# A change to a kernel

A Trainium2 kernel in Tile for eight cores. Each change is traced through the code before it is run; then its result is given, and at the end why.

## The inputs

From the reference program:

~~~python
kernel_name = 'mk_flamingo_gated_d1_seqx_r8_ee8ec2'
~~~

The reference program's inputs, by name, type and shape, before any split over the cores:

~~~text
x: bfloat16 [32, 128, 128]
ctx_1024: bfloat16 [32, 128, 128]
g_xattn: bfloat16 [1]
g_ffn: bfloat16 [1]
L0_xattn_Wqkv: bfloat16 [128, 384]
L0_xattn_bqkv: bfloat16 [384]
L0_xattn_Wqkv_aux: bfloat16 [128, 384]
L0_xattn_bqkv_aux: bfloat16 [384]
L0_xattn_Wo: bfloat16 [128, 128]
L0_xattn_bo: bfloat16 [128]
L0_xattn_g: bfloat16 [16]
L0_ffn_gate_w: bfloat16 [64, 128]
L0_ffn_gate_bias: bfloat16 [64]
L0_ffn_We_gate: bfloat16 [64, 128, 64]
L0_ffn_We_up: bfloat16 [64, 128, 64]
L0_ffn_We_down: bfloat16 [64, 64, 128]
L0_ffn_Ws_gate: bfloat16 [128, 64]
L0_ffn_Ws_up: bfloat16 [128, 64]
L0_ffn_Ws_down: bfloat16 [64, 128]
~~~

## The kernel

This version passes the check below.

~~~python
from contextlib import ExitStack
import concourse.bass as bass
import concourse.tile as tile
from concourse import mybir
from concourse.kernels.custom_comms.operand import get_peer_info
from concourse.libnrt import ArmIdentity
ACT = mybir.ActivationFunctionType
ALU = mybir.AluOpType
AX = mybir.AxisListType
ENG = mybir.EngineType
F32 = mybir.dt.float32
BF = mybir.dt.bfloat16
I32 = mybir.dt.int32
NB = 4
H = 16
DH = 8
D = 128
E = 64
NP = 32
NH = 2
HB = NB // NH
SCALE = 1.0 / (DH ** 0.5)
def input_shard_spec():
    c = ("core_a", "core_b", "hbm")
    return {"x": (c, None, None), "ctx_1024": (c, None, None)}
def _root_of(arm, n):
    want = arm.logical - arm.logical % 8
    base = int(arm) - int(arm) % 8
    for k in range(base, base + 8):
        a = ArmIdentity(k, n=n)
        if a.logical == want:
            return a
    raise AssertionError
def kernel(tc: tile.TileContext, ins: dict, outs: list) -> None:
    nc = tc.nc
    out = outs[0]
    ctx = ExitStack()
    with ctx:
        ctx.enter_context(nc.allow_low_precision(reason="bf16 operands"))
        cst = ctx.enter_context(tc.sbuf_pool(name="cst", bufs=1))
        wrk = ctx.enter_context(tc.sbuf_pool(name="wrk", bufs=2))
        moe = ctx.enter_context(tc.sbuf_pool(name="moe", bufs=6))
        dram = ctx.enter_context(tc.tile_pool(name="dram", bufs=1, space=bass.MemoryType.DRAM))
        pbig = ctx.enter_context(tc.psum_pool(name="pbig", bufs=3))
        pm = ctx.enter_context(tc.psum_pool(name="pm", bufs=2))
        def big(dt=F32, n=512):
            return pbig.tile([128, 2, n], dt, name="big", tag="big")
        def misc(shape, dt=F32):
            return pm.tile(shape, dt, name="misc", tag="m")
        x_sb = cst.tile([128, NH, 2, D], BF, name="x_sb")
        c_sb = cst.tile([128, NH, 2, D], BF, name="c_sb")
        wq = cst.tile([128, 384], BF, name="wq")
        wa = cst.tile([128, 384], BF, name="wa")
        bcol = cst.tile([128, 2, 2], BF, name="bcol")
        bv = cst.tile([128, 2, D], BF, name="bv")
        bo = cst.tile([128, D], BF, name="bo")
        wo = cst.tile([128, D], BF, name="wo")
        gw = cst.tile([64, D], BF, name="gw")
        gb = cst.tile([128, E], BF, name="gb")
        gh = cst.tile([128, H], BF, name="gh")
        gx = cst.tile([128, 2], BF, name="gx")
        wg = cst.tile([128, E + 2, 64], BF, name="wg")
        wu = cst.tile([128, E + 2, 64], BF, name="wu")
        wd = cst.tile([128, NP + 1, D], BF, name="wd")
        def tok(ap):
            return ap.rearrange("b t d -> (b t) d").rearrange("(h p i) d -> p h (i d)", h=NH, i=2)
        def flat(t, h):
            return t[:, h].rearrange("p i d -> p (i d)")
        xin, cin = tok(ins["x"][:, :, :]), tok(ins["ctx_1024"][:, :, :])
        nc.sync.dma_start(out=flat(x_sb, 0), in_=xin[:, 0])
        nc.scalar.dma_start(out=c_sb[:].rearrange("p h i d -> p h (i d)"), in_=cin)
        nc.sync.dma_start(out=wq[:], in_=ins["L0_xattn_Wqkv"][:, :])
        nc.scalar.dma_start(out=wa[:], in_=ins["L0_xattn_Wqkv_aux"][:, :])
        for s, n in enumerate(("L0_xattn_bqkv", "L0_xattn_bqkv_aux")):
            nc.sync.dma_start(out=bcol[:, s, :], in_=ins[n][0:256].rearrange("(c p) -> p c", p=128))
        nc.sync.dma_start(out=gh[:], in_=ins["L0_xattn_g"][None, :].to_broadcast([128, H]))
        nc.sync.dma_start(out=flat(x_sb, 1), in_=xin[:, 1])
        nc.sync.dma_start(out=gx[:, 0:1], in_=ins["g_xattn"][None, :].to_broadcast([128, 1]))
        nc.sync.dma_start(out=gx[:, 1:2], in_=ins["g_ffn"][None, :].to_broadcast([128, 1]))
        for s, n in enumerate(("L0_xattn_bqkv", "L0_xattn_bqkv_aux")):
            nc.sync.dma_start(out=bv[:, s, :], in_=ins[n][256:384][None, :].to_broadcast([128, D]))
        nc.sync.dma_start(out=gw[:], in_=ins["L0_ffn_gate_w"][:, :])
        nc.sync.dma_start(out=bo[:], in_=ins["L0_xattn_bo"][None, :].to_broadcast([128, D]))
        nc.sync.dma_start(out=wo[:], in_=ins["L0_xattn_Wo"][:, :])
        nc.sync.dma_start(out=gb[:], in_=ins["L0_ffn_gate_bias"][None, :].to_broadcast([128, E]))
        nc.sync.dma_start(out=wg[:, E, :], in_=ins["L0_ffn_Ws_gate"][:, :])
        nc.sync.dma_start(out=wu[:, E, :], in_=ins["L0_ffn_Ws_up"][:, :])
        nc.sync.dma_start(out=wd[0:64, NP, :], in_=ins["L0_ffn_Ws_down"][:, :])
        for q in range(4):
            es = slice(q * 16, (q + 1) * 16)
            ps = slice(q * 8, (q + 1) * 8)
            nc.sync.dma_start(out=wg[:, es, :], in_=ins["L0_ffn_We_gate"][es, :, :].rearrange("e h f -> h e f"))
            nc.sync.dma_start(out=wu[:, es, :], in_=ins["L0_ffn_We_up"][es, :, :].rearrange("e h f -> h e f"))
            nc.sync.dma_start(out=wd[:, ps, :],
                              in_=ins["L0_ffn_We_down"][es, :, :].rearrange("(p two) f h -> (two f) p h", two=2))
        identb = cst.tile([128, 128], BF, name="identb")
        identf = cst.tile([128, 128], F32, name="identf")
        nc.vector.memset(identb[:], 0.0)
        mhalf = cst.tile([128, 2], F32, name="mhalf")
        nc.vector.memset(mhalf[:], -0.5)
        nc.gpsimd.affine_select(out=identb[:], in_=identb[:], compare_op=ALU.not_equal, fill=1.0, base=0,
                                pattern=[[-1, 128]], channel_multiplier=1)
        pidx = cst.tile([128, 1], I32, name="pidx")
        nc.gpsimd.iota(pidx[:], pattern=[[0, 1]], base=0, channel_multiplier=1)
        nc.gpsimd.memset(wg[:, E + 1, :], 0.0)
        nc.gpsimd.memset(wu[:, E + 1, :], 0.0)
        nc.gpsimd.memset(wd[64:128, NP, :], 0.0)
        jidx = cst.tile([128, 1], I32, name="jidx")
        jf = cst.tile([128, 1], F32, name="jf")
        jm = cst.tile([128, 4], BF, name="jm")
        warm = cst.tile([128, 1], F32, name="warm")
        nc.scalar.activation(warm[:], mhalf[:, 0:1], ACT.Exp)
        xnT = cst.tile([128, NB, 128], BF, name="xnT")
        cT = cst.tile([128, NB, 128], BF, name="cT")
        qbd = cst.tile([128, NB, 4, 128], BF, name="qbd")
        kT = cst.tile([128, 2, NB, 128], BF, name="kT")
        vau = cst.tile([128, 2, NB, H, DH + 1], BF, name="vau")
        xb = cst.tile([128, NH, 2, D], F32, name="xb")
        x1 = cst.tile([128, NH, 2, D], F32, name="x1")
        xhT = cst.tile([128, NH, 2, 128], BF, name="xhT")
        cwb = cst.tile([128, NH, NP, 256], BF, name="cwb")
        fin = cst.tile([128, NH, 2, D], BF, name="fin")
        every = cst.tile([128, 8, NH, 256], BF, name="every")
        for s in range(2):
            nc.vector.memset(vau[:, s, :, :, DH], 1.0)
        bcf = cst.tile([128, 2, 2], F32, name="bcf")
        gt = cst.tile([128, H], F32, name="gt")
        gate = cst.tile([128, 2, H], F32, name="gate")
        tg = cst.tile([128, 2], F32, name="tg")
        def ln_stats(src):
            st = wrk.tile([128, 2, 6], F32, name="st", tag="st")
            mv = wrk.tile([128, 2, 2], F32, name="mv", tag="mv")
            ve = wrk.tile([128, 2], F32, name="ve", tag="ve")
            rs = wrk.tile([128, 2], F32, name="rs", tag="rs")
            for i in range(2):
                nc.vector.bn_stats(st[:, i, :], src[:, i, :])
            for i in range(2):
                nc.vector.bn_aggr(mv[:, i, :], st[:, i, :])
            nc.vector.tensor_scalar(ve[:], mv[:, :, 1], 1e-5, None, op0=ALU.add)
            nc.gpsimd.tensor_tensor(rs[:], ve[:], mhalf[:], op=ALU.pow)
            return mv, rs
        def ln_apply(src, dst, mv, rs):
            for i in range(2):
                nc.vector.tensor_scalar(dst[:, i, :], src[:, i, :], mv[:, i, 0:1], rs[:, i:i + 1],
                                        op0=ALU.subtract, op1=ALU.mult)
        def t2(ap):
            return ap.rearrange("p (b t) -> p b t", b=HB)
        def evac_t(engine, dst, pt, h):
            o = dst[:, 2 * h:2 * h + 2, :].rearrange("d b (i p) -> d i b p", i=2)
            engine(o, pt[:].rearrange("d i (b p) -> d i b p", b=2))
        def project_v(sidx, src, w, h, pv):
            for b in range(HB):
                nc.tensor.matmul(pv[:, b * 128:(b + 1) * 128], lhsT=src[:, 2 * h + b, :], rhs=w[:, 256:384],
                                 start=True, stop=True)
        def evac_v(sidx, h, pv):
            nc.vector.tensor_tensor(vau[:, sidx, 2 * h:2 * h + 2, :, 0:DH],
                                    pv.rearrange("p (b h d) -> p b h d", b=HB, h=H),
                                    gate[:, sidx, :].unsqueeze(1).unsqueeze(3).to_broadcast([128, HB, H, DH]), op=ALU.mult)
        def ctx_kv(h):
            bs = slice(2 * h, 2 * h + 2)
            pt = misc([128, 2, 128], BF)
            for i in range(2):
                nc.tensor.transpose(pt[:, i, :], c_sb[:, h, i, :], identb[:])
            evac_t(nc.scalar.copy, cT, pt, h)
            ps = big()
            nc.tensor.matmul(ps[:, 0, 0:256], lhsT=wa[:, 128:256], rhs=cT[:, bs, :], start=True, stop=True)
            project_v(1, cT, wa, h, ps[:, 1, 0:256])
            return ps
        def ctx_k(h, ps):
            nc.scalar.activation(kT[:, 1, 2 * h:2 * h + 2, :], t2(ps[:, 0, 0:256]), ACT.Identity, bias=bcf[:, 1, 1:2])
        def x_T(h, xn):
            pt = misc([128, 2, 128], BF)
            for i in range(2):
                nc.tensor.transpose(pt[:, i, :], xn[:, i, :], identb[:])
            evac_t(nc.vector.tensor_copy, xnT, pt, h)
        def x_q(h):
            bs = slice(2 * h, 2 * h + 2)
            ps = big()
            nc.tensor.matmul(ps[:, 0, 0:256], lhsT=wq[:, 0:128], rhs=xnT[:, bs, :], start=True, stop=True)
            nc.tensor.matmul(ps[:, 1, 0:256], lhsT=wq[:, 128:256], rhs=xnT[:, bs, :], start=True, stop=True)
            qT = wrk.tile([128, 2, 128], BF, name="qT", tag="qT")
            nc.vector.tensor_scalar(qT[:], t2(ps[:, 0, 0:256]), bcf[:, 0, 0:1], None, op0=ALU.add)
            for b in range(2):
                nc.vector.tensor_tensor(qbd[:, 2 * h + b], qT[:, b].unsqueeze(1).to_broadcast([128, 4, 128]),
                                        jm[:].unsqueeze(2).to_broadcast([128, 4, 128]), op=ALU.mult)
            return ps
        def x_k(h, ps):
            o, i = kT[:, 0, 2 * h:2 * h + 2, :], t2(ps[:, 1, 0:256])
            if h == 0:
                nc.scalar.activation(o, i, ACT.Identity, bias=bcf[:, 0, 1:2])
            else:
                nc.vector.tensor_scalar(o, i, bcf[:, 0, 1:2], None, op0=ALU.add)
        def x_v(h):
            pv = misc([128, 256])
            project_v(0, xnT, wq, h, pv[:])
            evac_v(0, h, pv[:])
        dsv = cst.tile([128, NB, 2 * H], F32, name="dsv")
        atT = {}
        def attention(b):
            h, k2 = divmod(b, HB)
            if k2 == 0:
                atT[h] = wrk.tile([128, 2, 128], BF, name="atT", tag="atT")
            o = misc([128, 2, H, DH + 1])
            for s in (1, 0):
                for c in range(2):
                    ps = big()
                    for k in range(2):
                        i = c * 2 + k
                        r = slice(32 * i, 32 * i + 32)
                        nc.tensor.matmul(ps[:, k, :], lhsT=kT[r, s, b, :], rhs=qbd[r, b, :, :], start=True, stop=True)
                    e = moe.tile([128, 8, 128], BF, name="e", tag="e")
                    nc.scalar.activation(e[:], ps[:].rearrange("p a n -> p (a n)"), ACT.Exp)
                    for hh in range(8):
                        hd = c * 8 + hh
                        nc.tensor.matmul(o[:, s, hd, :], lhsT=e[:, hh, :], rhs=vau[:, s, b, hd, :], start=True, stop=True)
            combine(b, o)
        def combine(b, o):
            h, k2 = divmod(b, HB)
            of = o[:].rearrange("p s h e -> p (s h) e")
            nc.vector.reciprocal(dsv[:, b, :], of[:, :, DH])
            t = wrk.tile([128, 2, H * DH], F32, name="t", tag="t")
            nc.vector.tensor_tensor(t[:].rearrange("p s (h d) -> p (s h) d", d=DH), of[:, :, 0:DH],
                                    dsv[:, b, :].unsqueeze(2).to_broadcast([128, 2 * H, DH]), op=ALU.mult)
            at = wrk.tile([128, D], BF, name="at", tag="at")
            nc.vector.tensor_tensor(at[:], t[:, 0], t[:, 1], op=ALU.add)
            pt = misc([128, 128], BF)
            nc.tensor.transpose(pt[:], at[:], identb[:])
            nc.vector.tensor_copy(atT[h][:, :, k2 * 64:(k2 + 1) * 64], pt[:].rearrange("c (i p) -> c i p", i=2))
        def outproj(h):
            pw = misc([128, 2, D])
            for i in range(2):
                nc.tensor.matmul(pw[:, i, :], lhsT=atT[h][:, i, :], rhs=wo[:], start=True, stop=True)
            nc.vector.scalar_tensor_tensor(x1[:, h], pw[:], tg[:, 0:1], xb[:, h], op0=ALU.mult, op1=ALU.add)
        def route(h):
            xf = wrk.tile([128, HB, D], F32, name="xf", tag="xf")
            ln_apply(x1[:, h], xf, *ln_stats(x1[:, h]))
            pt = misc([128, HB, 128])
            for i in range(HB):
                nc.tensor.transpose(pt[:, i, :], xf[:, i, :], identf[:])
            xl = wrk.tile([128, HB, 128], BF, name="xl", tag="xl")
            nc.vector.tensor_copy(xhT[:, h], pt[:])
            nc.vector.tensor_tensor(xl[:], pt[:], xhT[:, h], op=ALU.subtract)
            pl = misc([128, HB, E])
            for i in range(HB):
                nc.tensor.matmul(pl[:, i, :], lhsT=xhT[:, h, i, :], rhs=gwT[:], start=True, stop=False)
                nc.tensor.matmul(pl[:, i, :], lhsT=xl[:, i, :], rhs=gwT[:], start=False, stop=True)
            sg = wrk.tile([128, HB, E], F32, name="sg", tag="sg")
            nc.scalar.activation(sg[:], pl[:], ACT.Tanh, scale=0.5)
            nc.vector.tensor_scalar(sg[:], sg[:], 0.5, 0.5, op0=ALU.mult, op1=ALU.add)
            sc = wrk.tile([128, HB, E], F32, name="sc", tag="sc")
            nc.vector.tensor_tensor(sc[:], sg[:], gbf[:].unsqueeze(1).to_broadcast([128, HB, E]), op=ALU.add)
            gs = wrk.tile([128, HB, 8], F32, name="gs", tag="gs")
            g8 = wrk.tile([128, HB, 8, 8], F32, name="g8", tag="g8")
            t8 = wrk.tile([128, HB, 8], F32, name="t8", tag="t8")
            gm = wrk.tile([128, HB, 8], F32, name="gm", tag="gm")
            for i in range(HB):
                for g in range(8):
                    nc.vector.max(g8[:, i, g, :], sc[:, i, g * 8:(g + 1) * 8])
            nc.vector.tensor_tensor(gs[:], g8[:, :, :, 0], g8[:, :, :, 1], op=ALU.add)
            for i in range(HB):
                nc.vector.max(t8[:, i, :], gs[:, i, :])
                nc.vector.tensor_scalar(gm[:, i, :], gs[:, i, :], t8[:, i, 3:4], None, op0=ALU.is_ge)
            nc.vector.tensor_scalar(gm[:], gm[:], 1e30, -1e30, op0=ALU.mult, op1=ALU.add)
            mk = wrk.tile([128, HB, E], F32, name="mk", tag="mk")
            nc.vector.tensor_tensor(mk[:].rearrange("p b (g e) -> p (b g) e", g=8),
                                    sc[:].rearrange("p b (g e) -> p (b g) e", g=8),
                                    gm[:].rearrange("p b g -> p (b g)").unsqueeze(2).to_broadcast([128, HB * 8, 8]), op=ALU.add)
            m8 = wrk.tile([128, HB, 8], F32, name="m8", tag="m8")
            w = wrk.tile([128, HB, E], F32, name="w", tag="w")
            den = wrk.tile([128, HB], F32, name="den", tag="den")
            for i in range(HB):
                nc.vector.max(m8[:, i, :], mk[:, i, :])
                nc.vector.scalar_tensor_tensor(w[:, i, :], mk[:, i, :], m8[:, i, 7:8], sg[:, i, :],
                                               op0=ALU.is_ge, op1=ALU.mult, accum_out=den[:, i:i + 1])
            rd = wrk.tile([128, HB], F32, name="rd", tag="rd")
            nc.vector.tensor_scalar(rd[:], den[:], 1e-20, None, op0=ALU.add)
            nc.vector.reciprocal(rd[:], rd[:])
            wb = wrk.tile([128, HB, E], BF, name="wb", tag="wb")
            for i in range(HB):
                nc.vector.tensor_scalar(wb[:, i, :], w[:, i, :], rd[:, i:i + 1], 2.5, op0=ALU.mult, op1=ALU.mult)
            pt = misc([64, HB, 128], BF)
            for i in range(HB):
                nc.tensor.transpose(pt[:, i, :], wb[:, i, :], identb[:])
            wT = wrk.tile([64, HB * 128], BF, name="wT", tag="wT")
            nc.vector.tensor_copy(wT[:], pt[:].rearrange("e b t -> e (b t)"))
            wdr = dram.tile([E, HB * 128], BF, name=f"wdr{h}")
            nc.sync.dma_start(out=wdr[:], in_=wT[:])
            for q in range(4):
                for two in range(2):
                    src = wdr[:].rearrange("(p two) t -> two p t", two=2)[two, q * 8:(q + 1) * 8, :]
                    nc.sync.dma_start(out=cwb[two * 64:two * 64 + 64, h, q * 8:(q + 1) * 8, :],
                                      in_=src.unsqueeze(0).to_broadcast([64, 8, HB * 128]))
        def experts(h):
            N = 256
            y = misc([128, 2, D])
            groups = [(NP,)] + [(2 * g, 2 * g + 1) for g in range(NP // 2)]
            first = True
            for gi, prs in enumerate(groups):
                pg = big()
                n = len(prs)
                for t, w in ((0, wg), (1, wu)):
                    for k, p in enumerate(prs):
                        nc.tensor.matmul(pg[:, t, k * N:(k + 1) * N], lhsT=w[:, 2 * p:2 * p + 2, :].rearrange("h e f -> h (e f)"),
                                         rhs=xhT[:, h], start=True, stop=True)
                s = moe.tile([128, 2, N], BF, name="s", tag="s")
                nc.scalar.activation(s[:, 0:n, :], pg[:, 0, 0:n * N].rearrange("p (k t) -> p k t", k=n), ACT.Silu)
                u = moe.tile([128, 2, N], BF, name="u", tag="u")
                uin = pg[:, 1, 0:n * N].rearrange("p (k t) -> p k t", k=n)
                if gi % 3 == 2:
                    uc = moe.tile([128, 2, N], BF, name="uc", tag="uc")
                    nc.scalar.copy(uc[:], uin)
                    uin = uc[:]
                nc.vector.tensor_tensor(u[:, 0:n, :], uin, s[:, 0:n, :], op=ALU.mult)
                if n == 2:
                    hm = moe.tile([128, 2, N], BF, name="hm", tag="hm")
                    eng = nc.gpsimd if gi % 3 and gi < len(groups) - 2 else nc.vector
                    eng.tensor_tensor(hm[:], u[:], cwb[:, h, prs[0]:prs[0] + 2, :], op=ALU.mult)
                else:
                    hm = u
                for k, p in enumerate(prs):
                    for i in range(HB):
                        last = gi == len(groups) - 1 and k == n - 1
                        nc.tensor.matmul(y[:, i, :], lhsT=hm[:, k, i * 128:(i + 1) * 128], rhs=wd[:, p, :],
                                         start=first, stop=last, skip_group_check=True)
                        first = False
                yield
            nc.vector.scalar_tensor_tensor(fin[:, h], y[:], tg[:, 1:2], x1[:, h], op0=ALU.mult, op1=ALU.add)
        gwT = cst.tile([128, E], BF, name="gwT")
        gbf = cst.tile([128, E], F32, name="gbf")
        def prepare():
            nc.scalar.activation(tg[:], gx[:], ACT.Tanh)
            nc.gpsimd.tensor_copy(identf[:], identb[:])
            nc.gpsimd.tensor_copy(gbf[:], gb[:])
            ptg = misc([128, E], BF)
            nc.tensor.transpose(ptg[:], gw[:], identb[0:64, 0:64])
            nc.vector.tensor_copy(gwT[:], ptg[:])
            bg = cst.tile([128, 2, D], F32, name="bg")
            for s in range(2):
                nc.gpsimd.tensor_tensor(bg[:, s, :].rearrange("p (h d) -> p h d", d=DH),
                                        bv[:, s, :].rearrange("p (h d) -> p h d", d=DH),
                                        gate[:, s, :].unsqueeze(2).to_broadcast([128, H, DH]), op=ALU.mult)
            bs = cst.tile([128, D], BF, name="bs")
            nc.gpsimd.tensor_tensor(bs[:], bg[:, 0], bg[:, 1], op=ALU.add)
            pt = misc([128, 128], BF)
            nc.tensor.transpose(pt[:], bs[:], identb[:])
            bT = cst.tile([128, 128], BF, name="bT")
            nc.vector.tensor_copy(bT[:], pt[:])
            pc = misc([128, D])
            nc.tensor.matmul(pc[:], lhsT=bT[:], rhs=wo[:], start=True, stop=True)
            crow = cst.tile([128, D], F32, name="crow")
            nc.vector.tensor_tensor(crow[:], pc[:], bo[:], op=ALU.add)
            nc.vector.tensor_scalar(crow[:], crow[:], tg[:, 0:1], None, op0=ALU.mult)
            for h in range(NH):
                nc.gpsimd.tensor_tensor(xb[:, h], x_sb[:, h], crow[:].unsqueeze(1).to_broadcast([128, 2, D]), op=ALU.add)
        n_arm = 128
        with tc.collective(replica_groups=[list(range(8))], shared_outs=[every[:]], sems=NH) as cc:
            def ship(h):
                ov = out[:, :, :].rearrange("(r b) t d -> r (b t) d", r=8)[:, h * 256:(h + 1) * 256, :]
                ov = ov.rearrange("r (p i) d -> p r (i d)", i=2)
                for arm in tc.SwitchCoreId([ENG.Pool, ENG.SP], n=n_arm):
                    root = _root_of(arm, n_arm)
                    rank = arm.logical % 8
                    if rank:
                        pi = get_peer_info(arm.pa, root.pa)
                        cc.remote_dma(every[:, rank, h, :], flat(fin, h), remote_sem=cc.sems[h],
                                      pid=pi.peer_pid, routing_id=pi.peer_routing_id, dma_engine_mask=pi.peer_dma_mask)
                    else:
                        total = 0
                        for k in range(int(arm) - int(arm) % 8, int(arm) - int(arm) % 8 + 8):
                            a = ArmIdentity(k, n=n_arm)
                            if k != int(arm):
                                total += bin(get_peer_info(a.pa, root.pa).peer_dma_mask).count("1")
                        if h == 0:
                            cc.wait_entry_barrier(synchronizes=[every[:]])
                        nc.sync.dma_start(out=ov[:, 0], in_=flat(fin, h))
                        cc.wait_inc(cc.sems[h], total, acquire=[every[:, :, h, :]])
                        nc.sync.dma_start(out=ov[:, 1:8], in_=every[:, 1:8, h, :])
            with tc.manual_schedule(engines={ENG.Activation, ENG.DVE, ENG.Pool}):
                l0 = ln_stats(x_sb[:, 0])
                nc.vector.tensor_scalar(jidx[:], pidx[:], 3, 3, op0=ALU.logical_shift_right, op1=ALU.bitwise_and)
                nc.vector.tensor_copy(jf[:], jidx[:])
                for j in range(4):
                    nc.vector.tensor_scalar(jm[:, j:j + 1], jf[:], float(j), SCALE, op0=ALU.is_equal, op1=ALU.mult)
                c0 = ctx_kv(0)
                xn0 = wrk.tile([128, 2, D], BF, name="xn", tag="xn")
                ln_apply(x_sb[:, 0], xn0, *l0)
                nc.vector.tensor_copy(bcf[:], bcol[:])
                ctx_k(0, c0)
                x_T(0, xn0)
                p0 = x_q(0)
                x_k(0, p0)
                nc.scalar.activation(gt[:], gh[:], ACT.Tanh, scale=0.5)
                for k in range(2):
                    nc.vector.tensor_scalar(gate[:, k, :], gt[:], k - 0.5, 0.5, op0=ALU.mult, op1=ALU.add)
                evac_v(1, 0, c0[:, 1, 0:256])
                x_v(0)
                l1 = ln_stats(x_sb[:, 1])
                xn1 = wrk.tile([128, 2, D], BF, name="xn", tag="xn")
                ln_apply(x_sb[:, 1], xn1, *l1)
                attention(0)
                x_T(1, xn1)
                p1 = x_q(1)
                x_k(1, p1)
                x_v(1)
                c1 = ctx_kv(1)
                ctx_k(1, c1)
                evac_v(1, 1, c1[:, 1, 0:256])
            with tc.manual_schedule(engines={ENG.Activation}):
                attention(1)
                prepare()
                outproj(0)
                attention(2)
                route(0)
                attention(3)
                outproj(1)
                e0 = experts(0)
                for _ in range(4):
                    next(e0)
                route(1)
                for _ in e0:
                    pass
                ship(0)
                for _ in experts(1):
                    pass
                ship(1)
~~~

## The check

Each version is built for the chip and then run in the instruction-level simulator with its race detector on. The run must end, and the outputs must be finite and agree with the reference within bounds. A version can fail by a data race, a semaphore race, a deadlock, NaN or inf, wrong values, a read of memory that it has not written, or a refusal by the build. The simulator fills memory that was never written with NaN and refuses most reads of bytes that still belong to an earlier tile. Tile gives a tile its slot at its first write; tiles of one tag take their slots in the order in which the code first writes them, while other ready work may be reordered; a deadlock over slots is found when the kernel is built.

## Change 1, to the kernel above

~~~diff
--- before.py
+++ after.py
@@ -39,12 +39,14 @@
         ctx.enter_context(nc.allow_low_precision(reason="bf16 operands"))
         cst = ctx.enter_context(tc.sbuf_pool(name="cst", bufs=1))
         wrk = ctx.enter_context(tc.sbuf_pool(name="wrk", bufs=2))
-        moe = ctx.enter_context(tc.sbuf_pool(name="moe", bufs=6))
+        moe = ctx.enter_context(tc.sbuf_pool(name="moe", bufs=3))
+        hmp = ctx.enter_context(tc.sbuf_pool(name="hmp", bufs=8))
         dram = ctx.enter_context(tc.tile_pool(name="dram", bufs=1, space=bass.MemoryType.DRAM))
         pbig = ctx.enter_context(tc.psum_pool(name="pbig", bufs=3))
-        pm = ctx.enter_context(tc.psum_pool(name="pm", bufs=2))
-        def big(dt=F32, n=512):
-            return pbig.tile([128, 2, n], dt, name="big", tag="big")
+        pm = ctx.enter_context(tc.psum_pool(name="pm", bufs=1))
+        po = ctx.enter_context(tc.psum_pool(name="po", bufs=1))
+        def big():
+            return pbig.tile([128, 2, 512], F32, name="big", tag="big")
         def misc(shape, dt=F32):
             return pm.tile(shape, dt, name="misc", tag="m")
         x_sb = cst.tile([128, NH, 2, D], BF, name="x_sb")
@@ -148,84 +150,103 @@
         def evac_t(engine, dst, pt, h):
             o = dst[:, 2 * h:2 * h + 2, :].rearrange("d b (i p) -> d i b p", i=2)
             engine(o, pt[:].rearrange("d i (b p) -> d i b p", b=2))
-        def project_v(sidx, src, w, h, pv):
-            for b in range(HB):
-                nc.tensor.matmul(pv[:, b * 128:(b + 1) * 128], lhsT=src[:, 2 * h + b, :], rhs=w[:, 256:384],
-                                 start=True, stop=True)
-        def evac_v(sidx, h, pv):
-            nc.vector.tensor_tensor(vau[:, sidx, 2 * h:2 * h + 2, :, 0:DH],
-                                    pv.rearrange("p (b h d) -> p b h d", b=HB, h=H),
-                                    gate[:, sidx, :].unsqueeze(1).unsqueeze(3).to_broadcast([128, HB, H, DH]), op=ALU.mult)
-        def ctx_kv(h):
-            bs = slice(2 * h, 2 * h + 2)
-            pt = misc([128, 2, 128], BF)
+        def transpose2(src, ident, dt):
+            pt = misc([128, 2, 128], dt)
             for i in range(2):
-                nc.tensor.transpose(pt[:, i, :], c_sb[:, h, i, :], identb[:])
-            evac_t(nc.scalar.copy, cT, pt, h)
-            ps = big()
-            nc.tensor.matmul(ps[:, 0, 0:256], lhsT=wa[:, 128:256], rhs=cT[:, bs, :], start=True, stop=True)
-            project_v(1, cT, wa, h, ps[:, 1, 0:256])
-            return ps
-        def ctx_k(h, ps):
-            nc.scalar.activation(kT[:, 1, 2 * h:2 * h + 2, :], t2(ps[:, 0, 0:256]), ACT.Identity, bias=bcf[:, 1, 1:2])
-        def x_T(h, xn):
-            pt = misc([128, 2, 128], BF)
-            for i in range(2):
-                nc.tensor.transpose(pt[:, i, :], xn[:, i, :], identb[:])
-            evac_t(nc.vector.tensor_copy, xnT, pt, h)
-        def x_q(h):
+                nc.tensor.transpose(pt[:, i, :], src[:, i, :], ident[:])
+            return pt
+        def project(src, w, h, with_q):
             bs = slice(2 * h, 2 * h + 2)
             ps = big()
-            nc.tensor.matmul(ps[:, 0, 0:256], lhsT=wq[:, 0:128], rhs=xnT[:, bs, :], start=True, stop=True)
-            nc.tensor.matmul(ps[:, 1, 0:256], lhsT=wq[:, 128:256], rhs=xnT[:, bs, :], start=True, stop=True)
+            if with_q:
+                nc.tensor.matmul(ps[:, 0, 0:256], lhsT=w[:, 0:128], rhs=src[:, bs, :], start=True, stop=True)
+            nc.tensor.matmul(ps[:, 0, 256:512], lhsT=w[:, 128:256], rhs=src[:, bs, :], start=True, stop=True)
+            for b in range(HB):
+                nc.tensor.matmul(ps[:, 1, b * 128:(b + 1) * 128], lhsT=src[:, 2 * h + b, :], rhs=w[:, 256:384],
+                                 start=True, stop=True)
+            return ps
+        def evac_v(k, h, ps):
+            nc.vector.tensor_tensor(vau[:, k, 2 * h:2 * h + 2, :, 0:DH],
+                                    ps[:, 1, 0:256].rearrange("p (b h d) -> p b h d", b=HB, h=H),
+                                    gate[:, k, :].unsqueeze(1).unsqueeze(3).to_broadcast([128, HB, H, DH]), op=ALU.mult)
+        def evac_k(k, h, ps, act):
+            o, i = kT[:, k, 2 * h:2 * h + 2, :], t2(ps[:, 0, 256:512])
+            if act:
+                nc.scalar.activation(o, i, ACT.Identity, bias=bcf[:, k, 1:2])
+            else:
+                nc.vector.tensor_scalar(o, i, bcf[:, k, 1:2], None, op0=ALU.add)
+        def evac_q(ps):
             qT = wrk.tile([128, 2, 128], BF, name="qT", tag="qT")
             nc.vector.tensor_scalar(qT[:], t2(ps[:, 0, 0:256]), bcf[:, 0, 0:1], None, op0=ALU.add)
-            for b in range(2):
-                nc.vector.tensor_tensor(qbd[:, 2 * h + b], qT[:, b].unsqueeze(1).to_broadcast([128, 4, 128]),
-                                        jm[:].unsqueeze(2).to_broadcast([128, 4, 128]), op=ALU.mult)
-            return ps
-        def x_k(h, ps):
-            o, i = kT[:, 0, 2 * h:2 * h + 2, :], t2(ps[:, 1, 0:256])
-            if h == 0:
-                nc.scalar.activation(o, i, ACT.Identity, bias=bcf[:, 0, 1:2])
-            else:
-                nc.vector.tensor_scalar(o, i, bcf[:, 0, 1:2], None, op0=ALU.add)
-        def x_v(h):
-            pv = misc([128, 256])
-            project_v(0, xnT, wq, h, pv[:])
-            evac_v(0, h, pv[:])
-        dsv = cst.tile([128, NB, 2 * H], F32, name="dsv")
+            return qT
+        def mask_q(b, qT):
+            nc.vector.tensor_tensor(qbd[:, b], qT[:, b % 2].unsqueeze(1).to_broadcast([128, 4, 128]),
+                                    jm[:].unsqueeze(2).to_broadcast([128, 4, 128]), op=ALU.mult)
+        def project_second():
+            mv, rs = ln_stats(x_sb[:, 1])
+            yield
+            xn = wrk.tile([128, 2, D], BF, name="xn", tag="xn")
+            ln_apply(x_sb[:, 1], xn, mv, rs)
+            yield
+            pt = transpose2(xn, identb, BF)
+            evac_t(nc.vector.tensor_copy, xnT, pt, 1)
+            yield
+            ps = project(xnT, wq, 1, True)
+            qT = evac_q(ps)
+            evac_k(0, 1, ps, False)
+            evac_v(0, 1, ps)
+            yield
+            pt = transpose2(c_sb[:, 1], identb, BF)
+            evac_t(nc.vector.tensor_copy, cT, pt, 1)
+            mask_q(2, qT)
+            yield
+            pc = project(cT, wa, 1, False)
+            evac_k(1, 1, pc, False)
+            evac_v(1, 1, pc)
+            mask_q(3, qT)
+        rcp = cst.tile([128, NB, 2 * H], F32, name="rcp")
         atT = {}
-        def attention(b):
+        units = [(b, k, c) for b in range(NB) for k in (1, 0) for c in range(2)]
+        sps, es, ots = {}, {}, {}
+        def scores(n):
+            if n >= len(units):
+                return
+            b, k, c = units[n]
+            sps[n] = big()
+            for m in range(2):
+                r = slice(32 * (2 * c + m), 32 * (2 * c + m) + 32)
+                nc.tensor.matmul(sps[n][:, m, :], lhsT=kT[r, k, b, :], rhs=qbd[r, b, :, :], start=True, stop=True)
+        def exps(n):
+            es[n] = moe.tile([128, 8, 128], BF, name="e", tag="e")
+            nc.scalar.activation(es[n][:], sps.pop(n)[:].rearrange("p a n -> p (a n)"), ACT.Exp)
+        def values(n):
+            b, k, c = units[n]
+            if b not in ots:
+                ots[b] = po.tile([128, 2, H, DH + 1], F32, name="o", tag="o")
+            e = es.pop(n)
+            for m in range(8):
+                hd = 8 * c + m
+                nc.tensor.matmul(ots[b][:, k, hd, :], lhsT=e[:, m, :], rhs=vau[:, k, b, hd, :], start=True, stop=True)
+        def combine(b):
             h, k2 = divmod(b, HB)
             if k2 == 0:
                 atT[h] = wrk.tile([128, 2, 128], BF, name="atT", tag="atT")
-            o = misc([128, 2, H, DH + 1])
-            for s in (1, 0):
-                for c in range(2):
-                    ps = big()
-                    for k in range(2):
-                        i = c * 2 + k
-                        r = slice(32 * i, 32 * i + 32)
-                        nc.tensor.matmul(ps[:, k, :], lhsT=kT[r, s, b, :], rhs=qbd[r, b, :, :], start=True, stop=True)
-                    e = moe.tile([128, 8, 128], BF, name="e", tag="e")
-                    nc.scalar.activation(e[:], ps[:].rearrange("p a n -> p (a n)"), ACT.Exp)
-                    for hh in range(8):
-                        hd = c * 8 + hh
-                        nc.tensor.matmul(o[:, s, hd, :], lhsT=e[:, hh, :], rhs=vau[:, s, b, hd, :], start=True, stop=True)
-            combine(b, o)
-        def combine(b, o):
-            h, k2 = divmod(b, HB)
-            of = o[:].rearrange("p s h e -> p (s h) e")
-            nc.vector.reciprocal(dsv[:, b, :], of[:, :, DH])
+            of = ots[b][:].rearrange("p s h e -> p (s h) e")
+            nc.vector.reciprocal(rcp[:, b, :], of[:, :, DH])
             t = wrk.tile([128, 2, H * DH], F32, name="t", tag="t")
             nc.vector.tensor_tensor(t[:].rearrange("p s (h d) -> p (s h) d", d=DH), of[:, :, 0:DH],
-                                    dsv[:, b, :].unsqueeze(2).to_broadcast([128, 2 * H, DH]), op=ALU.mult)
+                                    rcp[:, b, :].unsqueeze(2).to_broadcast([128, 2 * H, DH]), op=ALU.mult)
             at = wrk.tile([128, D], BF, name="at", tag="at")
             nc.vector.tensor_tensor(at[:], t[:, 0], t[:, 1], op=ALU.add)
+            yield
             pt = misc([128, 128], BF)
             nc.tensor.transpose(pt[:], at[:], identb[:])
             nc.vector.tensor_copy(atT[h][:, :, k2 * 64:(k2 + 1) * 64], pt[:].rearrange("c (i p) -> c i p", i=2))
+            yield
+            if k2 == HB - 1:
+                outproj(h)
+                yield
+                yield from route(h)
         def outproj(h):
             pw = misc([128, 2, D])
             for i in range(2):
@@ -233,20 +254,26 @@
             nc.vector.scalar_tensor_tensor(x1[:, h], pw[:], tg[:, 0:1], xb[:, h], op0=ALU.mult, op1=ALU.add)
         def route(h):
             xf = wrk.tile([128, HB, D], F32, name="xf", tag="xf")
-            ln_apply(x1[:, h], xf, *ln_stats(x1[:, h]))
+            mv, rs = ln_stats(x1[:, h])
+            yield
+            ln_apply(x1[:, h], xf, mv, rs)
+            yield
             pt = misc([128, HB, 128])
             for i in range(HB):
                 nc.tensor.transpose(pt[:, i, :], xf[:, i, :], identf[:])
             xl = wrk.tile([128, HB, 128], BF, name="xl", tag="xl")
             nc.vector.tensor_copy(xhT[:, h], pt[:])
             nc.vector.tensor_tensor(xl[:], pt[:], xhT[:, h], op=ALU.subtract)
+            yield
             pl = misc([128, HB, E])
             for i in range(HB):
                 nc.tensor.matmul(pl[:, i, :], lhsT=xhT[:, h, i, :], rhs=gwT[:], start=True, stop=False)
                 nc.tensor.matmul(pl[:, i, :], lhsT=xl[:, i, :], rhs=gwT[:], start=False, stop=True)
             sg = wrk.tile([128, HB, E], F32, name="sg", tag="sg")
+            yield
             nc.scalar.activation(sg[:], pl[:], ACT.Tanh, scale=0.5)
             nc.vector.tensor_scalar(sg[:], sg[:], 0.5, 0.5, op0=ALU.mult, op1=ALU.add)
+            yield
             sc = wrk.tile([128, HB, E], F32, name="sc", tag="sc")
             nc.vector.tensor_tensor(sc[:], sg[:], gbf[:].unsqueeze(1).to_broadcast([128, HB, E]), op=ALU.add)
             gs = wrk.tile([128, HB, 8], F32, name="gs", tag="gs")
@@ -254,17 +281,21 @@
             t8 = wrk.tile([128, HB, 8], F32, name="t8", tag="t8")
             gm = wrk.tile([128, HB, 8], F32, name="gm", tag="gm")
             for i in range(HB):
+                yield
                 for g in range(8):
                     nc.vector.max(g8[:, i, g, :], sc[:, i, g * 8:(g + 1) * 8])
+            yield
             nc.vector.tensor_tensor(gs[:], g8[:, :, :, 0], g8[:, :, :, 1], op=ALU.add)
             for i in range(HB):
                 nc.vector.max(t8[:, i, :], gs[:, i, :])
                 nc.vector.tensor_scalar(gm[:, i, :], gs[:, i, :], t8[:, i, 3:4], None, op0=ALU.is_ge)
             nc.vector.tensor_scalar(gm[:], gm[:], 1e30, -1e30, op0=ALU.mult, op1=ALU.add)
+            yield
             mk = wrk.tile([128, HB, E], F32, name="mk", tag="mk")
             nc.vector.tensor_tensor(mk[:].rearrange("p b (g e) -> p (b g) e", g=8),
                                     sc[:].rearrange("p b (g e) -> p (b g) e", g=8),
                                     gm[:].rearrange("p b g -> p (b g)").unsqueeze(2).to_broadcast([128, HB * 8, 8]), op=ALU.add)
+            yield
             m8 = wrk.tile([128, HB, 8], F32, name="m8", tag="m8")
             w = wrk.tile([128, HB, E], F32, name="w", tag="w")
             den = wrk.tile([128, HB], F32, name="den", tag="den")
@@ -272,12 +303,14 @@
                 nc.vector.max(m8[:, i, :], mk[:, i, :])
                 nc.vector.scalar_tensor_tensor(w[:, i, :], mk[:, i, :], m8[:, i, 7:8], sg[:, i, :],
                                                op0=ALU.is_ge, op1=ALU.mult, accum_out=den[:, i:i + 1])
+            yield
             rd = wrk.tile([128, HB], F32, name="rd", tag="rd")
             nc.vector.tensor_scalar(rd[:], den[:], 1e-20, None, op0=ALU.add)
             nc.vector.reciprocal(rd[:], rd[:])
             wb = wrk.tile([128, HB, E], BF, name="wb", tag="wb")
             for i in range(HB):
                 nc.vector.tensor_scalar(wb[:, i, :], w[:, i, :], rd[:, i:i + 1], 2.5, op0=ALU.mult, op1=ALU.mult)
+            yield
             pt = misc([64, HB, 128], BF)
             for i in range(HB):
                 nc.tensor.transpose(pt[:, i, :], wb[:, i, :], identb[:])
@@ -290,45 +323,60 @@
                     src = wdr[:].rearrange("(p two) t -> two p t", two=2)[two, q * 8:(q + 1) * 8, :]
                     nc.sync.dma_start(out=cwb[two * 64:two * 64 + 64, h, q * 8:(q + 1) * 8, :],
                                       in_=src.unsqueeze(0).to_broadcast([64, 8, HB * 128]))
-        def experts(h):
-            N = 256
-            y = misc([128, 2, D])
-            groups = [(NP,)] + [(2 * g, 2 * g + 1) for g in range(NP // 2)]
-            first = True
-            for gi, prs in enumerate(groups):
-                pg = big()
-                n = len(prs)
-                for t, w in ((0, wg), (1, wu)):
-                    for k, p in enumerate(prs):
-                        nc.tensor.matmul(pg[:, t, k * N:(k + 1) * N], lhsT=w[:, 2 * p:2 * p + 2, :].rearrange("h e f -> h (e f)"),
-                                         rhs=xhT[:, h], start=True, stop=True)
-                s = moe.tile([128, 2, N], BF, name="s", tag="s")
-                nc.scalar.activation(s[:, 0:n, :], pg[:, 0, 0:n * N].rearrange("p (k t) -> p k t", k=n), ACT.Silu)
-                u = moe.tile([128, 2, N], BF, name="u", tag="u")
-                uin = pg[:, 1, 0:n * N].rearrange("p (k t) -> p k t", k=n)
-                if gi % 3 == 2:
-                    uc = moe.tile([128, 2, N], BF, name="uc", tag="uc")
-                    nc.scalar.copy(uc[:], uin)
-                    uin = uc[:]
-                nc.vector.tensor_tensor(u[:, 0:n, :], uin, s[:, 0:n, :], op=ALU.mult)
-                if n == 2:
-                    hm = moe.tile([128, 2, N], BF, name="hm", tag="hm")
-                    eng = nc.gpsimd if gi % 3 and gi < len(groups) - 2 else nc.vector
-                    eng.tensor_tensor(hm[:], u[:], cwb[:, h, prs[0]:prs[0] + 2, :], op=ALU.mult)
-                else:
-                    hm = u
-                for k, p in enumerate(prs):
-                    for i in range(HB):
-                        last = gi == len(groups) - 1 and k == n - 1
-                        nc.tensor.matmul(y[:, i, :], lhsT=hm[:, k, i * 128:(i + 1) * 128], rhs=wd[:, p, :],
-                                         start=first, stop=last, skip_group_check=True)
-                        first = False
-                yield
-            nc.vector.scalar_tensor_tensor(fin[:, h], y[:], tg[:, 1:2], x1[:, h], op0=ALU.mult, op1=ALU.add)
+        NG = NP // 2 + 1
+        glist = [(h, g) for h in range(NH) for g in range(NG)]
+        gus, ss, us, hms = {}, {}, {}, {}
+        ybox = []
+        def pairs_of(g):
+            return (NP,) if g == 0 else (2 * g - 2, 2 * g - 1)
+        def gate_up(n):
+            if n >= len(glist):
+                return
+            h, g = glist[n]
+            gus[n] = big()
+            for t, w in ((0, wg), (1, wu)):
+                for k, p in enumerate(pairs_of(g)):
+                    nc.tensor.matmul(gus[n][:, t, k * 256:(k + 1) * 256],
+                                     lhsT=w[:, 2 * p:2 * p + 2, :].rearrange("h e f -> h (e f)"),
+                                     rhs=xhT[:, h], start=True, stop=True)
+        def silu_mul(n, copy):
+            h, g = glist[n]
+            w = 256 * len(pairs_of(g))
+            gu = gus.pop(n)
+            s = moe.tile([128, 512], BF, name="s", tag="s")
+            nc.scalar.activation(s[:, 0:w], gu[:, 0, 0:w], ACT.Silu)
+            uin = gu[:, 1, 0:w]
+            if copy:
+                uc = moe.tile([128, 512], BF, name="uc", tag="uc")
+                nc.scalar.copy(uc[:, 0:w], uin)
+                uin = uc[:, 0:w]
+            us[n] = hmp.tile([128, 512], BF, name="u", tag="u")
+            nc.vector.tensor_tensor(us[n][:, 0:w], uin, s[:, 0:w], op=ALU.mult)
+        def weigh(n, pool):
+            h, g = glist[n]
+            if g == 0:
+                hms[n] = us.pop(n)
+                return
+            hms[n] = hmp.tile([128, 512], BF, name="hm", tag="hm")
+            p = pairs_of(g)[0]
+            eng = nc.gpsimd if pool else nc.vector
+            eng.tensor_tensor(hms[n][:], us.pop(n)[:], cwb[:, h, p:p + 2, :].rearrange("p k t -> p (k t)"), op=ALU.mult)
+        def down(n):
+            h, g = glist[n]
+            if not ybox:
+                ybox.append(po.tile([128, NH, 2, D], F32, name="y", tag="o"))
+            y = ybox[0]
+            hm = hms.pop(n)
+            prs = pairs_of(g)
+            for k, p in enumerate(prs):
+                for i in range(2):
+                    nc.tensor.matmul(y[:, h, i, :], lhsT=hm[:, k * 256 + i * 128:k * 256 + (i + 1) * 128], rhs=wd[:, p, :],
+                                     start=n == 0 and k == 0 and i == 0, stop=g == NG - 1 and k == 1, skip_group_check=True)
+            if g == NG - 1:
+                nc.vector.scalar_tensor_tensor(fin[:, h], y[:, h], tg[:, 1:2], x1[:, h], op0=ALU.mult, op1=ALU.add)
         gwT = cst.tile([128, E], BF, name="gwT")
         gbf = cst.tile([128, E], F32, name="gbf")
         def prepare():
-            nc.scalar.activation(tg[:], gx[:], ACT.Tanh)
             nc.gpsimd.tensor_copy(identf[:], identb[:])
             nc.gpsimd.tensor_copy(gbf[:], gb[:])
             ptg = misc([128, E], BF)
@@ -339,12 +387,16 @@
                 nc.gpsimd.tensor_tensor(bg[:, s, :].rearrange("p (h d) -> p h d", d=DH),
                                         bv[:, s, :].rearrange("p (h d) -> p h d", d=DH),
                                         gate[:, s, :].unsqueeze(2).to_broadcast([128, H, DH]), op=ALU.mult)
+            yield
             bs = cst.tile([128, D], BF, name="bs")
             nc.gpsimd.tensor_tensor(bs[:], bg[:, 0], bg[:, 1], op=ALU.add)
+            yield
+            yield
             pt = misc([128, 128], BF)
             nc.tensor.transpose(pt[:], bs[:], identb[:])
             bT = cst.tile([128, 128], BF, name="bT")
             nc.vector.tensor_copy(bT[:], pt[:])
+            yield
             pc = misc([128, D])
             nc.tensor.matmul(pc[:], lhsT=bT[:], rhs=wo[:], start=True, stop=True)
             crow = cst.tile([128, D], F32, name="crow")
@@ -354,72 +406,89 @@
                 nc.gpsimd.tensor_tensor(xb[:, h], x_sb[:, h], crow[:].unsqueeze(1).to_broadcast([128, 2, D]), op=ALU.add)
         n_arm = 128
         with tc.collective(replica_groups=[list(range(8))], shared_outs=[every[:]], sems=NH) as cc:
-            def ship(h):
-                ov = out[:, :, :].rearrange("(r b) t d -> r (b t) d", r=8)[:, h * 256:(h + 1) * 256, :]
-                ov = ov.rearrange("r (p i) d -> p r (i d)", i=2)
+            def ship():
+                ovs = [out[:, :, :].rearrange("(r b) t d -> r (b t) d", r=8)[:, h * 256:(h + 1) * 256, :]
+                       .rearrange("r (p i) d -> p r (i d)", i=2) for h in range(NH)]
                 for arm in tc.SwitchCoreId([ENG.Pool, ENG.SP], n=n_arm):
                     root = _root_of(arm, n_arm)
                     rank = arm.logical % 8
                     if rank:
                         pi = get_peer_info(arm.pa, root.pa)
-                        cc.remote_dma(every[:, rank, h, :], flat(fin, h), remote_sem=cc.sems[h],
-                                      pid=pi.peer_pid, routing_id=pi.peer_routing_id, dma_engine_mask=pi.peer_dma_mask)
+                        for h in range(NH):
+                            cc.remote_dma(every[:, rank, h, :], flat(fin, h), remote_sem=cc.sems[h],
+                                          pid=pi.peer_pid, routing_id=pi.peer_routing_id, dma_engine_mask=pi.peer_dma_mask)
                     else:
                         total = 0
                         for k in range(int(arm) - int(arm) % 8, int(arm) - int(arm) % 8 + 8):
                             a = ArmIdentity(k, n=n_arm)
                             if k != int(arm):
                                 total += bin(get_peer_info(a.pa, root.pa).peer_dma_mask).count("1")
-                        if h == 0:
-                            cc.wait_entry_barrier(synchronizes=[every[:]])
-                        nc.sync.dma_start(out=ov[:, 0], in_=flat(fin, h))
-                        cc.wait_inc(cc.sems[h], total, acquire=[every[:, :, h, :]])
-                        nc.sync.dma_start(out=ov[:, 1:8], in_=every[:, 1:8, h, :])
-            with tc.manual_schedule(engines={ENG.Activation, ENG.DVE, ENG.Pool}):
+                        cc.wait_entry_barrier(synchronizes=[every[:]])
+                        for h in range(NH):
+                            nc.sync.dma_start(out=ovs[h][:, 0], in_=flat(fin, h))
+                            cc.wait_inc(cc.sems[h], total, acquire=[every[:, :, h, :]])
+                            nc.sync.dma_start(out=ovs[h][:, 1:8], in_=every[:, 1:8, h, :])
+            jobs = []
+            def step():
+                for j in list(jobs):
+                    try:
+                        next(j)
+                    except StopIteration:
+                        jobs.remove(j)
+            with tc.manual_schedule(engines={ENG.Activation, ENG.DVE, ENG.Pool, ENG.PE}):
                 l0 = ln_stats(x_sb[:, 0])
                 nc.vector.tensor_scalar(jidx[:], pidx[:], 3, 3, op0=ALU.logical_shift_right, op1=ALU.bitwise_and)
                 nc.vector.tensor_copy(jf[:], jidx[:])
                 for j in range(4):
                     nc.vector.tensor_scalar(jm[:, j:j + 1], jf[:], float(j), SCALE, op0=ALU.is_equal, op1=ALU.mult)
-                c0 = ctx_kv(0)
+                evac_t(nc.scalar.copy, cT, transpose2(c_sb[:, 0], identb, BF), 0)
+                pc = project(cT, wa, 0, False)
                 xn0 = wrk.tile([128, 2, D], BF, name="xn", tag="xn")
                 ln_apply(x_sb[:, 0], xn0, *l0)
                 nc.vector.tensor_copy(bcf[:], bcol[:])
-                ctx_k(0, c0)
-                x_T(0, xn0)
-                p0 = x_q(0)
-                x_k(0, p0)
+                evac_k(1, 0, pc, True)
                 nc.scalar.activation(gt[:], gh[:], ACT.Tanh, scale=0.5)
+                evac_t(nc.vector.tensor_copy, xnT, transpose2(xn0, identb, BF), 0)
+                px = project(xnT, wq, 0, True)
+                qT0 = evac_q(px)
+                evac_k(0, 0, px, True)
+                nc.scalar.activation(tg[:], gx[:], ACT.Tanh)
+                mask_q(0, qT0)
+                scores(0)
                 for k in range(2):
                     nc.vector.tensor_scalar(gate[:, k, :], gt[:], k - 0.5, 0.5, op0=ALU.mult, op1=ALU.add)
-                evac_v(1, 0, c0[:, 1, 0:256])
-                x_v(0)
-                l1 = ln_stats(x_sb[:, 1])
-                xn1 = wrk.tile([128, 2, D], BF, name="xn", tag="xn")
-                ln_apply(x_sb[:, 1], xn1, *l1)
-                attention(0)
-                x_T(1, xn1)
-                p1 = x_q(1)
-                x_k(1, p1)
-                x_v(1)
-                c1 = ctx_kv(1)
-                ctx_k(1, c1)
-                evac_v(1, 1, c1[:, 1, 0:256])
-            with tc.manual_schedule(engines={ENG.Activation}):
-                attention(1)
-                prepare()
-                outproj(0)
-                attention(2)
-                route(0)
-                attention(3)
-                outproj(1)
-                e0 = experts(0)
-                for _ in range(4):
-                    next(e0)
-                route(1)
-                for _ in e0:
-                    pass
-                ship(0)
-                for _ in experts(1):
-                    pass
-                ship(1)
+                evac_v(1, 0, pc)
+                evac_v(0, 0, px)
+                mask_q(1, qT0)
+                scores(1)
+                jobs.append(project_second())
+                for n in range(len(units)):
+                    scores(n + 2)
+                    exps(n)
+                    step()
+                    if n >= 1:
+                        values(n - 1)
+                    if n >= 4 and n % 4 == 0:
+                        jobs.append(combine(n // 4 - 1))
+                    if n == 3:
+                        jobs.append(prepare())
+                    step()
+                gate_up(0)
+                values(len(units) - 1)
+                jobs.append(combine(NB - 1))
+                gate_up(1)
+                CL, DL = 5, 7
+                NT = len(glist)
+                for n in range(NT + DL):
+                    gate_up(n + 2)
+                    if n < NT:
+                        silu_mul(n, n % 2 == 1 and n < NT - 2)
+                    step()
+                    if 0 <= n - CL < NT:
+                        m = n - CL
+                        weigh(m, m % 3 != 0 and m < NT - 6)
+                    if 0 <= n - DL < NT:
+                        down(n - DL)
+                    step()
+                    if n == NT - 2:
+                        ship()
~~~

### Trace

1. The hunks in order.
 - Pools: `moe` goes 6 to 3 and `hmp` (8) is new. `pm` goes 2 to 1, and `po` (1) is new with tag "o".
 - Projection: `ctx_kv`, `x_T`, `x_q`, `x_k`, `x_v` become `transpose2`, `project`, `evac_*`, `mask_q` and the generator `project_second`. Columns 256:512 of bank 0 hold k, and bank 1 holds v.
 - Attention: split into `scores`, `exps`, `values` and generator `combine`. `o` moves to `po`.
 - `route`: becomes a generator, same arithmetic.
 - Experts: split into `gate_up`, `silu_mul`, `weigh`, `down`. One `y` [128, 2, 2, 128] covers both halves, tag "o".
 - `prepare`: becomes a generator, and `tg` moves earlier.
 - `ship`: one call for both halves.
 - Driver: `manual_schedule` over ACT, DVE, Pool and PE. Jobs advance twice per trip, and `ship()` sits at `n == NT - 2`.

2. PSUM space. `big` takes 2 x 512 x 4 = 4096 B, two banks, times 3 = 6 banks. `misc` is at most 2 x 128 x 4 = 1024 B, one bank. `o` is 2 x 16 x 9 x 4 = 1152 B and `y` is 2 x 2 x 128 x 4 = 2048 B, one shared slot. The total is 8 of 8 banks, so it fits.

3. SBUF space. `moe` with `hm` and `u` was 6 x 6144 = 36864 B. Now it is 3 x 4096 + 8 x 2048 = 28672 B. It shrinks.

4. Job timing in attention (A is the first step of a trip, B the second).
 - `project_second` runs 0A to 2B. `scores(8)`, the first use of half 1, is at n = 6, and `mask_q(2, qT)` and `mask_q(3, qT)` come at 2A and 2B.
 - `prepare` is appended at n = 3 and runs 3B to 5B, so `xb` is written at 5B.
 - `combine(0)` runs 4B, 5A, 5B.
 - `combine(1)` starts 8B, with `outproj(0)` at 9B after `xb`. Then `ln_stats` 10A, `ln_apply` 10B, `xhT[:, 0]` 11A, logits 11B, tanh 12A, and the weights at 15B.
 - `gate_up(0)` follows the loop, after 11A. Its operand exists.

5. Job timing in the experts. The tail of `route(0)`, with the `cwb` DMAs, runs at 0A. `weigh(1)` is at n = 6, later. `combine(3)` runs at 0A, `outproj(1)` 1A, `ln_stats` 1B, `ln_apply` 2A, `xhT[:, 1]` 2B, and its `cwb` at 7B. `gate_up(17)` is traced at n = 15 and `weigh(18)` at n = 23. Both readers follow the writers.

6. Can PE stall for good on a `big` slot? `scores(n + 2)` comes before `exps(n)`, so units n and n+1 are live and the third slot is needed. At 1B `project` takes it, after `exps(1)` released unit 1, and its `evac_q`, `evac_k`, `evac_v` are traced before `scores(4)`. Should slots rotate, `scores(4)` would wait for `exps(2)`, which sits on ACT and needs only the already issued `scores(2)`. No cycle. `gate_up(n + 2)` before `silu_mul(n)` has the same shape.

7. One `misc` slot. Every `pt` is read in the segment that writes it. `pl` spans a yield: for route(0) it is written at 11B and read at 12A with no other `misc` between. For route(1) it is written at 3A and read at 3B. The earlier `route(0)` job ended at 0A. That closes.

8. One "o" slot. `values(4)` at n = 5 writes the next `o`. `combine(0)` read the old one at 4B. The same distance holds for b = 2 and 3. `y` is first written by `down(0)` at n = 7, after `combine(3)` read `o` at 0A. No stall.

9. `hmp` depth. It is enough that `u` of trip n-8 is free at trip n. The longest holder is group 0, whose `u` becomes `hms` and is read by `down` 7 trips later, at n-1. `hm` lives from m+5 to m+7. `e` has two live at most. Eight and three suffice.

10. Does one start flag for `y` lose a half? `start=n == 0 and k == 0 and i == 0` clears the bank's bits once. By the Trainium skill's PSUM page, a matmul without the flag overwrites where the bit is clear and adds where it is set. The four 128-column ranges are disjoint, so each starts by overwriting and then accumulates. The DVE read of `y[:, 0]` at n = 23 shares the bank with `down(17)` at n = 24, and Tile orders same-bank pairs. This stands.

11. New operands. GpSimd in `weigh` reads `us`, `cwb` and writes `hms`, all SBUF. `silu_mul` widths are w = 256 for g = 0 and 512 otherwise, and `down` reads within them. Legal.

12. The ship. NG = 32 // 2 + 1 = 17, so `NT = len(glist)` = 34, DL = 7 and `range(NT + DL)` gives n = 0..40. `ship()` is called in the trip n = 32. Who wrote `fin` by then? The writer is `nc.vector.scalar_tensor_tensor(fin[:, h], ...)` inside `down(m)` when `g == NG - 1`, i.e. m = 16 or 33. `down(n - DL)` gives m = 16 at n = 23 and m = 33 at n = 40.

13. At n = 32 the last call was `down(25)`. `fin[:, 0]` is written, `fin[:, 1]` is not. Yet `ship` loops `for h in range(NH)`: on ranks 1 to 7 `cc.remote_dma(every[:, rank, h, :], flat(fin, h), ...)` with h = 1, and on the root `nc.sync.dma_start(out=ovs[h][:, 0], in_=flat(fin, h))`.

14. Could another line supply the bytes, or Tile reorder? No other line writes `fin`; it is a `cst` tile with no memset. Tile follows accesses in the order traced, so the read of `fin[:, 1]` at n = 32 and the write at n = 40 form a write-after-read pair. The write is made to wait for the DMA, and nothing makes the DMA wait for the write. In the earlier code `ship(1)` came after all of `experts(1)`. The placement does follow the last Pool `weigh` (m = 27, at n = 32), but not the last write of `fin`.

15. Is anything before that fatal? The switch now sits inside a manual schedule that includes Pool. The printed lines do not show how the builder handles that, so nothing is rested on it. The root's waits for `total` count sends made by every other arm, and those sends do not depend on these waits of the root. No hang is visible.

16. Weighing. The slot, space, bank and operand checks close. The certain fault, on every schedule, is the DMA read of `fin[:, 1]` eight trips before its only writer. Those bytes are the simulator's NaN fill. It is met as a read of never-written memory; if the copy itself is tolerated, the same fault would appear as NaN in the output. The forecast is a failure by unwritten memory.

Verdict before the run: it reads memory that it has not written, or goes out of bounds (chance of passing: 3 in 100).

### Result

The version read memory that it had not written, or went out of bounds.

~~~text
concourse.bass_interp.WorkerFailure: Worker process crashed during simulation: 6 (exit code 1), 7 (exit code 1)
Worker 6 raised RuntimeError: Attempt to read data for sbuf tensor fin_190 (id: 38) accessed memory that's uninitialized
(The other workers' errors are in this exception's `raised`, and on stderr.)
~~~

## Trying a fix

Steps 12 to 14 found it. Workers 6 and 7 read `fin_190`, the `fin` tile, through the half-1 `cc.remote_dma` at n = 32, while `down(33)` writes `fin[:, 1]` at n = 40. The ship has to follow that write.

~~~diff
--- before.py
+++ after.py
@@ -491,4 +491,4 @@
                         down(n - DL)
                     step()
-                    if n == NT - 2:
+                    if n == NT + DL - 1:
                         ship()
~~~

The condition is now true once, at n = 40, after `down(33)` in the same trip, so both halves of `fin` have a writer before each send and before the root's stores. Pool's last `weigh` is at n = 32, so its order relative to the switch is unchanged. No tile or count changes. What remains is a race or wrong value in the tail that the crash hid; the traced slot and bank checks make that unlikely. Chance of passing: 88 in 100.

The patched version passed the check.

The run confirms that `ship()` traced after `down(33)` passes; it was not run on a chip. The patch cures the fault. It gives up the earlier place of half 0's send, ready since trip 23; a send per half, each traced after the last write of its half, could keep that (not run).

Two corrections. "Workers 6 and 7 read `fin_190`": only worker 6's error is printed, and the half is inferred from the code. "Pool's last `weigh` is at n = 32": m = 27 fails `m % 3 != 0`, so it is m = 26, at n = 31.

## Why change 1 failed

The deciding rule comes from how Tile builds dependencies: it takes them from accesses in the order in which the code issues them, so a read placed before the only write does not wait for it. Before the change, `ship(h)` followed the whole of `experts(h)`, so each send already depended on its half's write.

A chip would be harmed too: by the code, nothing makes the DMA wait, so stale SBUF bytes would go out as half 1 of each core's result (not run).

The trace in hindsight. Steps 12 to 14 decided it, and the cause is the real one.

Step 14 has one false aside: "the last Pool `weigh` (m = 27, at n = 32)". The condition is `m % 3 != 0 and m < NT - 6`, and 27 is divisible by 3, so m = 27 goes to DVE. The last Pool one is m = 26, at n = 31. The finding does not depend on it.

Step 15 left open how the builder treats the switch inside a manual schedule that includes Pool. The patched version keeps it in that block and passes, which settles that doubt for this check. The slot, bank and accumulation closures of steps 2 and 6 to 10 concern lines that the patched version keeps. The run showed no second fault.

To carry over. When a software-pipelined loop delays its stages and a send is hoisted into the loop, compute the trip in which each slice of the sent tile gets its last write, and compare it with the trip of the send for every slice that the send loops over.
